# A change to a kernel

A Trainium2 kernel in raw Bass. Each change is traced through the code before it is run; then its result is given, and at the end why.

## The kernel

This version passes the check below. Parts that the changes do not touch are left out, as marked.

~~~python
from contextlib import ExitStack
import concourse.bass as bass
from concourse import mybir
F32 = mybir.dt.float32
I32 = mybir.dt.int32
U32 = mybir.dt.uint32
BF16 = mybir.dt.bfloat16
ALU = mybir.AluOpType
ACT = mybir.ActivationFunctionType
AX = mybir.AxisListType
ds = bass.ds
P = 128
EPS = 1e-5
DT_MID, DT_HALF = (0.1 + 0.001) / 2.0, (0.1 - 0.001) / 2.0
SHARP = 0.5
# ... lines 16 to 19 left out
SEG = 10
# ... lines 21 to 25 left out
def model_kernel(nc, x, W_dt_t, b_dt, W_bc_t, A_log, D_param, gate_t, fc1_t, fc1_b, mult_t, fc2_t,
                 fc2_b, s_fc1_t, s_fc1_b, s_mult, s_fc2_t, s_fc2_b, out):
    NB, T, D = x.shape
    N = A_log.shape[1]
    E, F = mult_t.shape[1], mult_t.shape[0]
    FS = s_mult.shape[0]
    TOK = NB * T
    TILES = TOK // P
# ... lines 34 to 55 left out
    with ExitStack() as ctx:
        def sb(name, shape, dt=F32):
            return ctx.enter_context(nc.sbuf_tensor(name, shape, dt))
        phase_sems = []
        phase_no = [0]
        def sem(name):
            phase_sems.append(nc.alloc_semaphore(f"{name}_of{phase_no[0]}"))
            return phase_sems[-1]
# ... lines 64 to 67 left out
        def wait(eng, signal, count):
            if not isinstance(count, int) or count > 0:
                eng.wait_ge(signal, count)
# ... lines 71 to 93 left out
        bank = ctx.enter_context(nc.psum_tensor("bank", [P, 8, 512], F32))
# ... lines 95 to 107 left out
        KS = FS // P
        GN = CH = GT * P
        LOGITS_AT = KD * E * 2 * F
        all_logits = arena_dt[:, LOGITS_AT:LOGITS_AT + TILES * (E + 1)].rearrange("p (i e) -> p i e", e=E + 1)
        with ExitStack() as part:
            def sb(name, shape, dt=F32):
                return part.enter_context(nc.sbuf_tensor(name, shape, dt))
            a_neg = sb("a_neg", [P, KD, N])
            c_tok = sb("c_tok", [P, TILES, N])
# ... lines 117 to 120 left out
            def first_stage(order, held):
# ... lines 122 to 124 left out
                def kept_at(j):
                    return ds(order[j] % (2 * held) * (GT * P), GT * P)
                weights_part = ExitStack()
                def sb(name, shape, dt=F32):
                    return weights_part.enter_context(nc.sbuf_tensor(f"{name}_in{held}", shape, dt))
# ... lines 130 to 135 left out
                def sb(name, shape, dt=F32):
                    return load_part.enter_context(nc.sbuf_tensor(f"{name}_in{held}", shape, dt))
# ... lines 138 to 148 left out
                parked = sems("parked")
# ... lines 150 to 161 left out
                with nc.Block() as block:
                    @block.sync
                    def _(sp):
# ... lines 165 to 170 left out
                        def load(g, c):
                            sp.dma_start(xin[c][:], group_rows(x_rows, order[g])).then_inc(x_loaded[c], 16)
                        for c in range(4):
                            load(c, c)
                        def store_bc(j, c):
                            sp.wait_ge(bc_kept, j + 1)
                            sp.dma_start(bc_rows[:, ds(order[j] * CH, CH)], bc[c][:]).then_inc(bc_sent[c], 16)
                        def park(j):
# ... lines 179 to 181 left out
                            at = kept_at(j)
                            sp.dma_start(x_parked[:, :, at], xs[:, :, at]).then_inc(parked[j % 2], 16)
                            sp.dma_start(dt_parked[:, :, at], dts[:, :, at]).then_inc(parked[j % 2], 16)
                        def step(it, c, g):
# ... lines 186 to 190 left out
                            sp.dma_start(group_rows(x_skip, order[g]), xin[c][:]).then_inc(skip_stored[c], 16)
# ... lines 192 to 253 left out
                    def _(dve):
# ... lines 255 to 281 left out
                        def keep_c(j):
                            dve.wait_ge(c_turned, j + 1)
                            dve.tensor_copy(c_tok[:, ds(order[j] * GT, GT), :],
# ... lines 285 to 307 left out
                    def _(pe):
                        pe.wait_ge(c_made, 10)
                        pe.wait_ge(c_loaded, 80)
                        def turn(g, s):
                            pe.wait_ge(xn_made, g + 1)
                            wait(pe, xT_written, g)
                            for k in range(KD):
                                for i in range(GT):
                                    last = pe.transpose(bank[:, 5 + k, i:GT * P:GT], xn[s][:, i, k * P:(k + 1) * P],
                                                        ident[:])
                            last.then_inc(xn_turned, 1)
# ... lines 319 to 338 left out
                        def step(it, c, g):
                            s = c % 2
                            turn(g, s)
# ... lines 342 to 351 left out
                    def _(act):
                        act.wait_ge(c_loaded, 80)
                        act.activation(a_neg[:], a_neg[:], ACT.Tanh, scale=SHARP / (A_HALF + 1e-8)).then_inc(c_a, 1)
                        act.wait_ge(c_a, 1)
                        act.activation(a_neg[:], a_neg[:], ACT.Exp, scale=A_HALF / SHARP).then_inc(c_a, 1)
# ... lines 357 to 360 left out
                        def normalise(g, c):
# ... lines 362 to 366 left out
                            for i in range(GT):
                                last = act.activation(xn[s][:, i, :], xin[c][:, i, :], ACT.Identity, bias=off[s][:, i:i + 1],
                                                      scale=rstd[s][:, i:i + 1])
                            last.then_inc(xn_made, 1)
                        def copy_xT(g):
# ... lines 372 to 374 left out
                            act.activation(xs[:, :, kept_at(g)], bank[:, 5:7, :], ACT.Copy).then_inc(xT_written, 1)
                        def logs(j, s):
# ... lines 377 to 379 left out
                            act.activation(bc[j % 4][:], bank[0:2 * N, 4, :], ACT.Copy).then_inc(bc_kept, 1)
# ... lines 381 to 383 left out
                            for e in range(KD):
                                last = act.activation(mag[s][:, e, :], bank[:, 2 * s + e, :], ACT.Abs, bias=bdt[:, e:e + 1])
                            last.then_inc(mag_made, 1)
                            act.wait_ge(mag_made, j + 1)
                            act.activation(mag[s][:], mag[s][:], ACT.Exp, scale=-1.0).then_inc(e_made, 1)
                            act.wait_ge(e_made, j + 1)
                            act.activation(mag[s][:], mag[s][:], ACT.Ln, bias=one_col[:, 0:1]).then_inc(l_made, 1)
# ... lines 391 to 399 left out
                        logs(GROUPS - 2, 0)
                        logs(GROUPS - 1, 1)
                load_part.close()
                end_phase()
                weights_part.close()
            first_stage(list(range(2 * KEEP, GROUPS)) + list(range(2 * KEEP)), KEEP)
            held = KEEP * T
            gT4 = arena_x[:, 0:KD * held].rearrange("p (k b t) -> p k b t", k=KD, b=KEEP)
            dtT4 = arena_dt[:, 0:KD * held].rearrange("p (k b t) -> p k b t", k=KD, b=KEEP)
            fast_part = ExitStack()
            def sb(name, shape, dt=F32):
                return fast_part.enter_context(nc.sbuf_tensor(name, shape, dt))
            TB = T // P
            TH = T // 2
            STATES = 3
            state = [sb(f"state{s}", [P, KD, T]) for s in range(STATES)]
            BUFS = 3
# ... lines 417 to 423 stand in the diff
            sgate = sb("sgate", [P, KD, E])
            sbx = sb("sbx", [P, 2 * KS])
            stats = sb("stats2", [P, GT, 6])
            meanvar = [sb(f"meanvar2_{s}", [P, GT, 2]) for s in range(2)]
            rstd = [sb(f"rstd2_{s}", [P, GT]) for s in range(2)]
            minus_mean = sb("minus_mean2", [P, GT])
            off = [sb(f"off2_{s}", [P, GT]) for s in range(2)]
            free_x, free_dt = [KD * held], [KD * held]
            def in_arena(arena, free, words):
                at = free[0]
                free[0] += words
                assert free[0] <= KD * TOK
                return arena[:, at:at + words]
            tanh_z = in_arena(arena_x, free_x, KD * T).rearrange("p (k t) -> p k t", k=KD)
            xnT = [in_arena(arena_x, free_x, KD * GN).rearrange("p (k t) -> p k t", k=KD) for _ in range(2)]
            xn2 = [in_arena(arena_x, free_x, GT * D).rearrange("p (i d) -> p i d", i=GT) for _ in range(2)]
            y_acc.append(in_arena(arena_dt, free_dt, TB * D).rearrange("p (t d) -> p t d", t=TB))
            sw1 = in_arena(arena_dt, free_dt, KD * 2 * FS).rearrange("p (k f) -> p k f", k=KD)
            HIDS = 3
            hid = [in_arena(arena_dt, free_dt, 2 * GN).rearrange("p (h t) -> p h t", h=2) for _ in range(HIDS)]
            assert free_dt[0] <= LOGITS_AT
# ... lines 445 to 460 stand in the diff
            batch_loaded = sems("batch_loaded", 2)
            s_loaded, pads_made = sem("s_loaded"), sem("pads_made")
            st_made, ag_made, ep_made, mean_turned, rs_made, off_made = [sem(n) for n in (
                "st_made", "ag_made", "ep_made", "mean_turned", "rs_made", "off_made")]
            xn2_made, xn2_turned, xnT_made, logits_done, logits_kept = [sem(n) for n in (
                "xn2_made", "xn2_turned", "xnT_made", "logits_done", "logits_kept")]
            gate_done, x_done, gate_kept, x_kept = [sem(n) for n in ("gate_done", "x_done", "gate_kept", "x_kept")]
            xn2_stored, hid_stored = sems("xn2_stored"), sems("hid_stored", HIDS)
            UNITS = NB * N
            EARLY_SLOTS = EARLY * KS
            MEASURED, ROOTED, NORMALISED, TURNED, COPIED, FIRST_SLOT = 10, 12, 11, 11, 12, 12
            def group_at(j, after):
                g = (j - after) // KS
                return [g] if (j - after) % KS == 0 and 0 <= g < EARLY else []
            def slot_at(j):
                q = j - FIRST_SLOT
                return [q] if 0 <= q < EARLY_SLOTS else []
            with nc.Block() as block:
                @block.scalar
                def _(act):
                    act.preload_act_table_set("exp_and_others")
                    def clamp_dt(b):
                        if b >= KEEP:
                            act.wait_ge(batch_loaded[b % 2], 32 * ((b - KEEP) // 2 + 1))
                        dt_b = dtT4[:, :, b % KEEP, :]
                        act.activation(dt_b, dt_b, ACT.Tanh, bias=tanh_bias[:, 0:1],
                                       scale=SHARP / (DT_HALF + 1e-8)).then_inc(dt_tanh, 1)
                    def make_dt(b):
                        act.wait_ge(dt_tanh, b + 1)
                        dt_b = dtT4[:, :, b % KEEP, :]
                        act.activation(dt_b, dt_b, ACT.Identity, bias=dt_mid[:, 0:1],
                                       scale=DT_HALF / SHARP).then_inc(dt_made, 1)
                    def tanhs(j):
                        b, n = j // N, j % N
                        if n == 0:
                            act.wait_ge(dt_made, b + 1)
                        wait(act, decay_made, 2 * j)
                        for k in range(KD):
                            last = act.activation(tanh_z[:, k, :], dtT4[:, k, b % KEEP, :], ACT.Tanh, scale=a_neg[:, k, n:n + 1])
                        last.then_inc(tanh_made, 1)
                    def exps(j, k):
# ... lines 502 to 517 stand in the diff
                        if n == 0:
                            wait(act, sq_summed, b - 1)
                            onto = sq[b % 2]
                        else:
                            before_last = (j - 2) // N * (N - 1) + (j - 2) % N
                            wait(act, sq_made, before_last)
                            onto = sq_one[j % 2]
                        act.activation(onto[:], state[j % STATES][:, :, 0:T:SEG], ACT.Square).then_inc(sq_taken, 1)
                    def keep_gate(q):
# ... lines 527 to 532 stand in the diff
                            wait(act, x_done, KS * (g - 1))
                            wait(act, logits_done, g - 1)
                        act.activation(xnT[g % 2][:, k, :], bank[:, SHARED, :], ACT.Copy).then_inc(xnT_made, 1)
                    clamp_dt(0)
                    make_dt(0)
                    tanhs(0)
                    exps(0, 0)
                    exps(0, 1)
                    for j in range(UNITS):
                        b, n = j // N, j % N
                        if j + 1 < UNITS:
                            tanhs(j + 1)
                            exps(j + 1, 0)
                        for g in group_at(j, COPIED):
# ... lines 547 to 555 stand in the diff
                        for g in group_at(j, COPIED):
                            copy_xnT(g, 1)
                        if n == 3 and b + 1 < NB:
# ... lines 559 to 568 stand in the diff
                    def times_dt(b, k):
                        pool.wait_ge(dt_made, b + 1)
                        g_b = gT4[:, k, b % KEEP, :]
                        pool.tensor_tensor(g_b, g_b, dtT4[:, k, b % KEEP, :], ALU.mult).then_inc(g_made, 1)
                    def add_square(j):
                        b, n = j // N, j % N
                        pool.wait_ge(sq_taken, j + 1)
                        if n > 0:
                            wait(pool, sq_made, b * (N - 1) + n - 1)
                            pool.tensor_tensor(sq[b % 2][:], sq[b % 2][:], sq_one[j % 2][:], ALU.add).then_inc(sq_made, 1)
                    def rstds(g):
                        c = g % 2
                        pool.wait_ge(ag_made, g + 1)
                        wait(pool, xn2_made, g - 1)
                        pool.tensor_scalar(rstd[c][:], meanvar[c][:, :, 1], EPS, None, ALU.add).then_inc(ep_made, 1)
                        pool.wait_ge(ep_made, g + 1)
                        pool.tensor_scalar(minus_mean[:], meanvar[c][:, :, 0], -1.0, None, ALU.mult).then_inc(mean_turned, 1)
                        pool.tensor_tensor(rstd[c][:], rstd[c][:], minus_half[:].to_broadcast([P, GT]), ALU.pow)\
                            .then_inc(rs_made, 1)
                        pool.wait_ge(mean_turned, g + 1)
                        pool.wait_ge(rs_made, g + 1)
                        pool.tensor_tensor(off[c][:], minus_mean[:], rstd[c][:], ALU.mult).then_inc(off_made, 1)
                    def normalise(g):
                        pool.wait_ge(off_made, g + 1)
                        wait(pool, xn2_turned, KD * (g - 1))
                        wait(pool, xn2_stored[g % 2], 16 * (g // 2))
                        for i in range(GT):
# ... lines 596 to 609 stand in the diff
                        for hf in range(2):
                            here = slice(hf * TH, (hf + 1) * TH)
                            pool.wait_ge(b_loaded[j % BUFS], 16 * (j // BUFS + 1))
                            wait(pool, turned, BY_PE * (j - STATES) + (2 if hf == 0 else BY_PE))
                            wait(pool, sq_taken, j - STATES + 1)
                            if n == 0 and hf == 0:
                                pool.wait_ge(g_made, KD * (b + 1))
                            pool.tensor_tensor(
                                state[j % STATES][:, :, here], gT4[:, :, b % KEEP, here],
                                b_all[j % BUFS][:, here].unsqueeze(1).to_broadcast([P, KD, TH]), ALU.mult).then_inc(u_made, 1)
                        if j > 1:
# ... lines 621 to 647 stand in the diff
                                    bank[:, TURN + (BY_PE * j + q) % 2, i * D + k * P:i * D + (k + 1) * P],
                                    state[j % STATES][:, k, t // GT * CH + t % GT:(t // GT + 1) * CH:GT], ident[:])
                        last.then_inc(turned, 1)
                    def add_squares(b):
                        pe.wait_ge(sq_made, (N - 1) * (b + 1))
                        wait(pe, norms_checked, b)
                        wait(pe, xnT_made, KD * min(EARLY, 2 * b))
                        wait(pe, logits_kept, min(EARLY, 2 * b - 1))
                        for k in range(KD):
                            last = pe.matmul(norms_in_psum, ones[:], sq[b % 2][:, k, :], start=(k == 0), stop=(k == KD - 1))
                        last.then_inc(sq_summed, 1)
                    def fc1(q, h):
                        g, i = q // KS, q % KS
                        if h == 0:
                            pe.wait_ge(xnT_made, KD * (g + 1))
                            wait(pe, x_kept, q)
                        else:
                            pe.wait_ge(gate_kept, q + 1)
                        for k in range(KD):
                            last = pe.matmul(bank[:, FC, :], sw1[:, k, (FS, 0)[h] + i * P:(FS, 0)[h] + (i + 1) * P],
                                             xnT[g % 2][:, k, :], start=(k == 0), stop=(k == KD - 1))
                        last.then_inc((gate_done, x_done)[h], 1)
# ... lines 670 to 675 left out
                        last.then_inc(logits_done, 1)
                    def turn_xn2(g, k):
                        pe.wait_ge(xn2_made, g + 1)
                        wait(pe, xnT_made, KD * g + k)
                        wait(pe, logits_kept, g)
                        wait(pe, norms_checked, (KS * g + TURNED) // N)
                        for i in range(GT):
                            last = pe.transpose(bank[:, SHARED, i * P:(i + 1) * P], xn2[g % 2][:, i, k * P:(k + 1) * P], ident[:])
                        last.then_inc(xn2_turned, 1)
                    pe.wait_ge(s_loaded, 48)
                    for j in range(UNITS):
                        turn(j, 0)
                        turn(j, 1)
                        if j > 0 and j % N == 0:
                            add_squares(j // N - 1)
                        for q in slot_at(j):
                            fc1(q, 0)
                        for g in group_at(j, TURNED):
# ... lines 694 to 700 stand in the diff
                            fc1(q, 1)
                            if q % KS == 1:
                                logits(q // KS)
                    add_squares(NB - 1)
                @block.vector
                def _(dve):
                    dve.memset(in_bounds[:], 1.0).then_inc(bounds_clear, 1)
                    dve.wait_ge(bounds_clear, 1)
                    def check(b):
                        dve.wait_ge(sq_summed, b + 1)
                        dve.scalar_tensor_tensor(in_bounds[:], norms_in_psum, NORM2_SURE,
                                                 in_bounds[:], ALU.is_le, ALU.min).then_inc(norms_checked, 1)
                        dve.wait_ge(norms_checked, b + 1)
                    dve.wait_ge(dt_made, 1)
                    dve.tensor_tensor(gT4[:, 0, 0, :], gT4[:, 0, 0, :], dtT4[:, 0, 0, :], ALU.mult).then_inc(g_made, 1)
                    def scan(j, k):
                        dve.wait_ge(decay_made, 2 * j + k + 1)
                        dve.wait_ge(u_made, 2 * (j + 1))
                        h = state[j % STATES][:, k, :]
# ... lines 720 to 730 stand in the diff
                                c_tok[:, b * TB + t, n:n + 1], y_acc[b % ACCS][:, t, :], ALU.mult, ALU.add)
# ... lines 732 to 739 stand in the diff
                        wait(dve, off_made, g - 1)
# ... lines 741 to 752 stand in the diff
                        dve.tensor_copy(all_logits[:, g * GT:(g + 1) * GT, 0:E],
                                        bank[:, SHARED, 0:GT * (E + 1)].rearrange("p (i e) -> p i e", e=E + 1)[:, :, 0:E])\
                           .then_inc(logits_kept, 1)
                    for j in range(UNITS):
                        b, n = j // N, j % N
                        scan(j, 0)
                        if j > 0:
                            add_y(j - 1, 0)
# ... lines 761 to 779 stand in the diff
                    check(NB - 1)
                    dve.tensor_reduce(all_in[:], in_bounds[:], AX.X, ALU.min).then_inc(checked, 1)
                    dve.wait_ge(checked, 1)
                    dve.tensor_scalar(out_of_bounds[:], all_in[:], 0.5, None, ALU.is_lt).then_inc(checked, 1)
                    dve.wait_ge(checked, 2)
                @block.sync
                def _(sp):
                    def rows_of(t, b):
                        return t[b * T:(b + 1) * T, :].rearrange("(h p i) d -> p h i d", p=P, i=GT)
                    def halves(buf):
                        return buf[:].rearrange("p (h i) d -> p h i d", i=GT)
                    def load(b):
                        c = b % ACCS
                        wait(sp, acc_stored[c], 16 * (b // ACCS))
                        if b >= ACCS:
# ... lines 795 to 802 stand in the diff
                        wait(sp, u_made, 2 * (j - BUFS + 1))
                        sp.dma_start(b_all[j % BUFS][:], bc_rows[n, b * T:(b + 1) * T].partition_broadcast(P))\
                          .then_inc(b_loaded[j % BUFS], 16)
                    def load_batch(b):
                        c = b % KEEP
                        sp.wait_ge(scanned, 2 * N * (b - KEEP + 1))
                        wait(sp, batch_loaded[b % 2], 32 * ((b - KEEP) // 2))
                        sp.dma_start(gT4[:, :, c, :], x_parked[:, :, c * T:(c + 1) * T]).then_inc(batch_loaded[b % 2], 16)
                        sp.dma_start(dtT4[:, :, c, :], dt_parked[:, :, c * T:(c + 1) * T]).then_inc(batch_loaded[b % 2], 16)
                    def store_xn2(g):
                        sp.wait_ge(xn2_made, g + 1)
                        sp.dma_start(group_rows(x_norm, g), xn2[g % 2]).then_inc(xn2_stored[g % 2], 16)
                    def store_hid(q):
                        sp.wait_ge(gate_kept, q + 1)
                        sp.wait_ge(x_kept, q + 1)
                        sp.dma_start(hid_rows[q], hid[q % HIDS]).then_inc(hid_stored[q % HIDS], 16)
                    for j in range(BUFS):
                        load_b(j)
# ... lines 821 to 825 left out
                    with nc.allow_non_contiguous_dma(reason="small constants, once"):
                        sp.dma_start(sbx[:], s_fc1_b.rearrange("(k p) -> p k", p=P)).then_inc(s_loaded, 16)
                    LATER = 5
                    for j in range(BUFS, UNITS + FIRST_SLOT + 2 + LATER + KS):
                        if j < UNITS:
# ... lines 831 to 835 left out
                        if j >= 2 * N and (j - 2 * N) % N == LATER and j // N - 2 + ACCS < NB:
                            load(j // N - 2 + ACCS)
                        for g in group_at(j - LATER, NORMALISED + 1):
                            store_xn2(g)
                        for q in slot_at(j - LATER - 1):
                            store_hid(q)
                    for c in range(ACCS):
                        sp.wait_ge(acc_stored[c], 16 * len(range(c, NB, ACCS)))
                    for c in range(2):
                        sp.wait_ge(xn2_stored[c], 16 * len(range(c, EARLY, 2)))
                    for c in range(HIDS):
                        sp.wait_ge(hid_stored[c], 16 * len(range(c, EARLY_SLOTS, HIDS)))
# ... lines 848 to 850 left out
            with nc.If(rescaled > 0):
# ... lines 852 to 856 left out
                with nc.Block() as block:
                    @block.scalar
                    def _(act):
                        act.preload_act_table_set("exp_and_others")
                        for b in range(NB):
                            dt_b = dtT4[:, :, b, :]
                            act.activation(dt_b, dt_b, ACT.Tanh, bias=tanh_bias[:, 0:1],
                                           scale=SHARP / (DT_HALF + 1e-8)).then_inc(whole_tanh, 1)
                            act.wait_ge(whole_tanh, b + 1)
                            act.activation(dt_b, dt_b, ACT.Identity, bias=dt_mid[:, 0:1],
                                           scale=DT_HALF / SHARP).then_inc(whole_dt, 1)
# ... lines 868 to 875 left out
                def sb(name, shape, dt=F32):
                    return scan_part.enter_context(nc.sbuf_tensor(name, shape, dt))
# ... lines 878 to 888 left out
                scale = sb("scale", [P, NB])
# ... lines 890 to 907 left out
                with nc.Block() as block:
# ... lines 909 to 932 left out
                    def _(act):
                        act.preload_act_table_set("exp_and_others")
                        def body(it, s, seg, L):
# ... lines 936 to 939 left out
                            act.activation(z, z, ACT.Exp, scale=DA_HALF / SHARP).then_inc(dA_made[s], 1)
# ... lines 941 to 967 left out
                    def _(dve):
# ... lines 969 to 972 left out
                        def body(it, s, seg, L):
                            at = ds(seg * SEG, L)
                            uu, cc = rows(u, L), rows(hc, L)
                            dve.wait_ge(b_spread, seg + 1)
                            for k in range(KD):
                                for half_no in range(2):
                                    n0 = half_no * HN
                                    last = dve.tensor_tensor(
                                        uu[:, k, n0:n0 + HN], gT[:, k, :, at].unsqueeze(1).to_broadcast([P, HN, NB, L]),
# ... lines 982 to 1003 left out
                            dve.reciprocal(scale[:], norm[:]).then_inc(inv_made, 1)
                            dve.wait_ge(inv_made, seg + 1)
                            dve.tensor_scalar(scale[:], scale[:], NORM_MAX, 1.0, ALU.mult, ALU.min).then_inc(scale_made, 1)
                            dve.wait_ge(scale_made, seg + 1)
                            dve.tensor_tensor(u3[:, :, :, 0], grid(h0), scale[:].unsqueeze(1).to_broadcast([P, R, NB]),
# ... lines 1009 to 1024 left out
                            for k in range(KD):
                                last = dve.tensor_reduce(gT[:, k, :, at], cc[:, k].rearrange("p n b t -> p b t n"), AX.X,
# ... lines 1027 to 1033 left out
                def sb(name, shape, dt=F32):
                    return turn_part.enter_context(nc.sbuf_tensor(name, shape, dt))
# ... lines 1036 to 1040 left out
                with nc.Block() as block:
# ... lines 1042 to 1051 left out
                    def _(act):
                        def body(i):
                            wait(act, y_turned, i)
                            act.activation(ycp[:], xT[:, :, ds(i * P, P)], ACT.Copy).then_inc(y_copied, 1)
# ... lines 1056 to 1076 left out
                def sb(name, shape, dt=F32):
                    return early_part.enter_context(nc.sbuf_tensor(name, shape, dt))
                sgate, sw1 = sb("egate", [P, KD, E]), sb("ew1", [P, KD, 2 * FS])
                sbx = sb("esbx", [P, 2 * KS])
                x2, xn2, xnT = sb("ex2", [P, GT, D]), sb("exn2", [P, GT, D]), sb("exnT", [P, KD, GN])
                hid = sb("ehid", [P, 2, GN])
                stats, meanvar, rstd = sb("estats", [P, GT, 6]), sb("emeanvar", [P, GT, 2]), sb("erstd", [P, GT])
                minus_mean, off = sb("eminus_mean", [P, GT]), sb("eoff", [P, GT])
                s_loaded, pads_made, x2_loaded, xn2_stored, hid_stored = [sem(n) for n in (
# ... lines 1086 to 1088 left out
                logits_done, logits_kept, gate_done, x_done, gate_kept, x_kept = [sem(n) for n in (
                    "elogits", "elogits_kept", "egate_done", "ex_done", "egate_kept", "ex_kept")]
                with nc.Block() as block:
                    @block.sync
                    def _(sp):
                        sp.dma_start(sgate[:], gate_t.rearrange("(k p) e -> p k e", p=P)).then_inc(s_loaded, 16)
                        sp.dma_start(sw1[:], s_fc1_t.rearrange("(k p) f -> p k f", p=P)).then_inc(s_loaded, 16)
                        with nc.allow_non_contiguous_dma(reason="small constants, once"):
                            sp.dma_start(sbx[:], s_fc1_b.rearrange("(k p) -> p k", p=P)).then_inc(s_loaded, 16)
                        for g in range(EARLY):
# ... lines 1099 to 1103 left out
                            for q in range(KS * g, KS * g + KS):
                                sp.wait_ge(gate_kept, q + 1)
                                sp.wait_ge(x_kept, q + 1)
                                sp.dma_start(hid_rows[q], hid[:]).then_inc(hid_stored, 16)
                                sp.wait_ge(hid_stored, 16 * (q + 1))
# ... lines 1109 to 1122 left out
                    def _(dve):
                        dve.wait_ge(s_loaded, 48)
                        for g in range(EARLY):
# ... lines 1126 to 1138 left out
                            for q in range(KS * g, KS * g + KS):
                                i = q % KS
                                dve.wait_ge(x_done, q + 1)
                                wait(dve, hid_stored, 16 * q)
                                dve.tensor_scalar(hid[:, 1, :], bank[:, 1, :], sbx[:, i:i + 1], None, ALU.add).then_inc(x_kept, 1)
                    @block.scalar
                    def _(act):
                        for g in range(EARLY):
# ... lines 1147 to 1149 left out
                            for i in range(GT):
                                last = act.activation(xn2[:, i, :], x2[:, i, :], ACT.Identity, bias=off[:, i:i + 1],
                                                      scale=rstd[:, i:i + 1])
                            last.then_inc(xn2_made, 1)
                            act.wait_ge(xn2_turned, g + 1)
                            wait(act, x_done, KS * g)
                            wait(act, logits_done, g)
                            act.activation(xnT[:], bank[:, 4:6, :], ACT.Copy).then_inc(xnT_made, 1)
                            for q in range(KS * g, KS * g + KS):
                                act.wait_ge(gate_done, q + 1)
                                wait(act, hid_stored, 16 * q)
                                act.activation(hid[:, 0, :], bank[:, 0, :], ACT.Copy).then_inc(gate_kept, 1)
                    @block.tensor
                    def _(pe):
                        pe.wait_ge(s_loaded, 48)
                        for g in range(EARLY):
# ... lines 1166 to 1178 left out
                            for q in range(KS * g, KS * g + KS):
# ... lines 1180 to 1185 left out
                                wait(pe, x_kept, q)
# ... lines 1187 to 1189 left out
                                last.then_inc(x_done, 1)
                early_part.close()
                end_phase()
        with ExitStack() as part:
            def sb(name, shape, dt=F32):
                return part.enter_context(nc.sbuf_tensor(name, shape, dt))
# ... lines 1196 to 1203 left out
            def sb(name, shape, dt=F32):
                return route_part.enter_context(nc.sbuf_tensor(name, shape, dt))
# ... lines 1206 to 1214 left out
            HIDS = 4
            hid = [sb(f"hidr{c}", [P, 2, GN])[:, :, :] for c in range(HIDS - 1)]
            hid.append(arena_x[:, late + 5 * GD:late + 6 * GD].rearrange("p (h t) -> p h t", h=2))
# ... lines 1218 to 1231 left out
            def chosen_like(at):
                return arena_x[:, at:at + CHOSEN].rearrange("p (i k e) -> p i k e", i=GT, k=TOPK)
# ... lines 1234 to 1253 left out
            HK, COLS = GK // 2, E * RING_COLS
# ... lines 1255 to 1261 left out
            def in_b2(shape, parts=P, dt=F32):
                at, words = room[0], 1
# ... lines 1264 to 1267 left out
                return b2[0:parts, at:at + words]
# ... lines 1269 to 1282 left out
            def in_left(words, parts):
                at = left_at[0]
                left_at[0] += words
                assert left_at[0] <= KD * TOK
                return arena_x[0:parts, at:at + words]
# ... lines 1288 to 1299 left out
            hid_loaded, late_stored = sems("hid_loaded", HIDS), sems("late_stored")
# ... lines 1301 to 1309 left out
            gate_done, x_done, gate_kept, x_kept, gelu_made, glu_made, o_done, rows_in, acc_made = [
                sem(n) for n in ("gate_done", "x_done", "gate_kept", "x_kept", "gelu_made", "glu_made",
# ... lines 1312 to 1328 left out
            def ring_free(eng, q):
                p = q - HIDS
# ... lines 1331 to 1335 left out
            with nc.Block() as block:
                @block.sync
                def _(sp):
# ... lines 1339 to 1345 left out
                    def store_late(e):
                        sp.wait_ge(gate_kept, e + 1)
                        sp.wait_ge(x_kept, e + 1)
                        sp.dma_start(hid_rows[EARLY_SLOTS + e], late_hid[e % 2]).then_inc(late_stored[e % 2], 16)
                    def load_hid(q):
# ... lines 1351 to 1354 left out
                        sp.dma_start(hid[q % HIDS], hid_rows[q]).then_inc(hid_loaded[q % HIDS], 16)
# ... lines 1356 to 1446 left out
                def _(pe):
                    def turn(n):
                        pe.wait_ge(xn2_made, n + 1)
                        wait(pe, xnT_made, n)
                        for k in range(KD):
                            for i in range(GT):
                                last = pe.transpose(bank[:, 4 + k, i * P:(i + 1) * P], xn2[:, i, k * P:(k + 1) * P], ident[:])
                        last.then_inc(xn2_turned, 1)
# ... lines 1455 to 1491 left out
                    def fc1(e):
# ... lines 1493 to 1495 left out
                        for h, bank_no, done, kept in ((FS, 0, gate_done, gate_kept), (0, 1, x_done, x_kept)):
# ... lines 1497 to 1516 left out
                    for s in range(SLOTS_ALL):
                        for n in late_at(s, 1):
                            turn(n)
# ... lines 1520 to 1540 left out
                def _(act):
# ... lines 1542 to 1544 left out
                    def normalise(n):
# ... lines 1546 to 1548 left out
                        for i in range(GT):
                            last = act.activation(xn2[:, i, :], x2[n % 2][:, i, :], ACT.Identity,
                                                  bias=off[:, i:i + 1], scale=rstd[:, i:i + 1])
                        last.then_inc(xn2_made, 1)
                    def copy_xnT(n):
                        act.wait_ge(xn2_turned, n + 1)
                        wait(act, logits_done, n)
                        wait(act, x_done, KS * n)
                        act.activation(xnT[:], bank[:, 4:6, :], ACT.Copy).then_inc(xnT_made, 1)
                    def keep_fc1(e):
# ... lines 1559 to 1561 left out
                        act.activation(late_hid[e % 2][:, 0, :], bank[:, 0, :], ACT.Copy).then_inc(gate_kept, 1)
                        act.wait_ge(x_done, e + 1)
                        act.activation(late_hid[e % 2][:, 1, :], bank[:, 1, :], ACT.Identity, bias=sb1[:, i:i + 1])\
                           .then_inc(x_kept, 1)
                    def rows_into(j, p):
# ... lines 1567 to 1570 left out
                        act.activation(bank[:, (6, 2)[p], :].rearrange("p (i d) -> p i d", i=2),
                                       xm[j % 2][:, 2 * p:2 * p + 2, :], ACT.Copy).then_inc(rows_in, 1)
                    def one_hot(g, h):
# ... lines 1574 to 1577 left out
                        for m in range(HK):
                            last = act.activation(slot_hot[h][:, m, :], number[:, 0:P], ACT.Abs, scale=-1.0,
                                                  bias=slot_block[g % 4][:, 0, h * HK + m:h * HK + m + 1])
                        last.then_inc(distances, 1)
                        act.wait_ge(distances, 2 * g + h + 1)
                        for m in range(HK):
                            at = h * HK + m
                            last = act.activation(slot_hot[h][:, m, :], slot_hot[h][:, m, :], ACT.Relu,
                                                  scale=minus_no[g % 4][:, at:at + 1], bias=choice_no[g % 4][:, at:at + 1])
                        last.then_inc(slots_hot, 1)
                    def gelu(q):
                        i = q % KS
                        act.wait_ge(hid_loaded[q % HIDS], 16 * (q // HIDS + 1))
                        act.activation(hid[q % HIDS][:, 0, :], hid[q % HIDS][:, 0, :], ACT.Gelu,
                                       bias=sb1[:, KS + i:KS + i + 1]).then_inc(gelu_made, 1)
                    def load_b1(m):
                        at = ds(m * B1P, B1P)
                        act.dma_start(b1[:, at], b1_row[at].partition_broadcast(P)).then_inc(w_loaded, 16)
# ... lines 1596 to 1598 left out
                    for s in range(SLOTS_ALL):
# ... lines 1600 to 1619 left out
                        if 1 <= s <= W2N:
                            at = ds((s - 1) * W2P, W2P)
                            act.dma_start(w2[:, :, at], w2_rows[:, :, at]).then_inc(w2_loaded, 16)
                        if W2N < s < W2N + W1N:
                            at = ds((s - W2N - 1) * W1P, W1P)
                            act.dma_start(w1[:, :, at], w1_rows[:, :, at]).then_inc(w_loaded, 16)
# ... lines 1626 to 1641 left out
                    at = ds(last_w1, W1P)
                    act.dma_start(w1[:, :, at], w1_rows[:, :, at]).then_inc(late_loaded, 16)
# ... lines 1644 to 1647 left out
                def _(dve):
# ... lines 1649 to 1732 left out
                    def glu(q):
# ... lines 1734 to 1736 left out
                        dve.tensor_tensor(sglu[j % 2][:, i, :], hid[q % HIDS][:, 0, :], hid[q % HIDS][:, 1, :], ALU.mult)\
# ... lines 1738 to 1844 left out
            def sb(name, shape, dt=F32):
                return exp_part.enter_context(nc.sbuf_tensor(name, shape, dt))
# ... lines 1847 to 1850 left out
            hid = [sb(f"hid{s}", [P, 2 * F]) for s in range(2)]
# ... lines 1852 to 1872 left out
            with nc.Block() as block:
# ... lines 1874 to 1981 left out
                def _(act):
                    act.preload_act_table_set("gelu_and_others")
                    def xT_copy(c, j):
# ... lines 1985 to 1987 left out
                        act.activation(xgT[s][:], bank[:, s, 0:D].rearrange("p (k t) -> p k t", k=KD), ACT.Copy)\
                           .then_inc(xgT_made, 1)
                    def gelu(c, j):
# ... lines 1991 to 1993 left out
                        act.activation(act_g[s][:], hid[s][:, F:2 * F], ACT.Gelu).then_inc(gelu_made, 1)
# ... lines 1995 to 1997 left out
                    def step(it, c, j):
# ... lines 1999 to 2003 left out
                        act.activation(gluT[s][:], bank[:, 4 + s, 0:F].rearrange("p (k t) -> p k t", t=P), ACT.Copy)\
# ... lines 2005 to 2009 left out
                def _(dve):
# ... lines 2011 to 2016 left out
                    def add_bias(c, j):
# ... lines 2018 to 2021 left out
                        dve.tensor_tensor(hid[s][:], bank[:, 2 + s, :], b1[:, ds(e_no * (2 * F), 2 * F)],
                                          ALU.add).then_inc(hid_made, 1)
                    def gate_glu(c, j):
# ... lines 2025 to 2028 left out
                        dve.tensor_tensor(glu[s][:], hid[s][:, 0:F], act_g[s][:], ALU.mult).then_inc(glu_made, 1)
# ... lines 2030 to 2099 left out
~~~

## The check

Each version is built for the chip and then run in the instruction-level simulator with its race detector on. The run must end, and the outputs must be finite and agree with the reference within bounds. A version can fail by a data race, a semaphore race, a deadlock, NaN or inf, wrong values, a read of memory that it has not written, or a refusal by the build. The simulator fills memory that was never written with NaN and refuses most reads of bytes that still belong to an earlier tile.

## Change 1, to the kernel above

~~~diff
--- before.py
+++ after.py
@@ -417,7 +417,6 @@
             b_all = [sb(f"b_all{s}", [P, T]) for s in range(BUFS)]
             sq = [sb(f"state_sq{s}", [P, KD, NORMS]) for s in range(2)]
             sq_one = [sb(f"sq_one{s}", [P, KD, NORMS]) for s in range(2)]
-            scaled = [sb(f"scaled{s}", [P, 3 * D]) for s in range(2)]
             ACCS = 3
             y_acc = [sb(f"y_acc{s}", [P, TB, D]) for s in range(2)]
             all_in = sb("all_in", [P, 1])
@@ -445,16 +444,14 @@
             def decay(k):
                 return bank[:, 2 * k:2 * k + 2, :].rearrange("p b t -> p (b t)")
             TURN, FC, SHARED = 4, 6, 7
-            STEPS = ((0, 1), (2, 3), (4, 5), (6,), (7,))
-            ON_DVE, ON_ACT = (0, 1, 4), (2, 3)
-            BY_DVE, BY_ACT, BY_PE = len(ON_DVE), len(ON_ACT), len(STEPS)
+            STEPS = ((0, 1), (2, 3), (4, 5), (6, 7))
+            BY_PE = len(STEPS)
             norms_in_psum = bank[:, SHARED, 64:64 + NORMS]
             tanh_made, decay_made, u_made = sem("z_tanh"), sem("decay_made"), sem("u_made")
             b_loaded = sems("b_loaded", BUFS)
             scanned, turned, y_added, sq_made, sq_summed = (
                 sem("scanned"), sem("turned"), sem("y_added"), sem("sq_made"), sem("sq_summed"))
             sq_taken = sem("sq_taken")
-            y_scaled, scaled_in = sem("y_scaled"), sem("scaled_in")
             norms_checked, bounds_clear, checked = sem("norms_checked"), sem("bounds_clear"), sem("checked")
             acc_loaded, acc_stored = sems("acc_loaded", ACCS), sems("acc_stored", ACCS)
             dt_tanh, dt_made, g_made = sem("dt_tanh"), sem("dt_made"), sem("g_made")
@@ -502,16 +499,6 @@
                         act.wait_ge(tanh_made, j + 1)
                         wait(act, scanned, 2 * (j - 1) + k + 1)
                         act.activation(decay(k), tanh_z[:, k, :], ACT.Exp, scale=DA_HALF / SHARP).then_inc(decay_made, 1)
-                    def scale_y(j, q):
-                        b, n = j // N, j % N
-                        act.wait_ge(turned, BY_PE * j + q + 1)
-                        wait(act, scaled_in, 16 * (j - 1))
-                        for i, t in enumerate(STEPS[q]):
-                            at = (t - 4) * D
-                            last = act.activation(scaled[j % 2][:, at:at + D],
-                                                  bank[:, TURN + (BY_PE * j + q) % 2, i * D:(i + 1) * D], ACT.Copy,
-                                                  scale=c_tok[:, b * TB + t, n:n + 1])
-                        last.then_inc(y_scaled, 1)
                     def square(j):
                         b, n = j // N, j % N
                         act.wait_ge(scanned, 2 * (j + 1))
@@ -527,6 +514,11 @@
                         act.wait_ge(gate_done, q + 1)
                         wait(act, hid_stored[q % HIDS], 16 * (q // HIDS))
                         act.activation(hid[q % HIDS][:, 0, :], bank[:, FC, :], ACT.Copy).then_inc(gate_kept, 1)
+                    def keep_x(q):
+                        i = q % KS
+                        act.wait_ge(x_done, q + 1)
+                        act.activation(hid[q % HIDS][:, 1, :], bank[:, FC, :], ACT.Identity, bias=sbx[:, i:i + 1])\
+                           .then_inc(x_kept, 1)
                     def copy_xnT(g, k):
                         act.wait_ge(xn2_turned, KD * g + k + 1)
                         if k == 0:
@@ -547,9 +539,8 @@
                             copy_xnT(g, 0)
                         for q in slot_at(j - 1):
                             keep_gate(q)
-                        if j > 0:
-                            scale_y(j - 1, 2)
-                            scale_y(j - 1, 3)
+                        for q in slot_at(j - 2):
+                            keep_x(q)
                         if j + 1 < UNITS:
                             exps(j + 1, 1)
                         square(j)
@@ -559,10 +550,9 @@
                             clamp_dt(b + 1)
                         if n == 4 and b + 1 < NB:
                             make_dt(b + 1)
-                    scale_y(UNITS - 1, 2)
-                    scale_y(UNITS - 1, 3)
                     for q in slot_at(UNITS - 1):
                         keep_gate(q)
+                        keep_x(q)
                 @block.gpsimd
                 def _(pool):
                     pool.memset(all_logits, -3.0e38).then_inc(pads_made, 1)
@@ -596,14 +586,6 @@
                             last = pool.tensor_scalar(xn2[g % 2][:, i, :], y_acc[g // 2 % ACCS][:, g % 2 * GT + i, :],
                                                       rstd[g % 2][:, i:i + 1], off[g % 2][:, i:i + 1], ALU.mult, ALU.add)
                         last.then_inc(xn2_made, 1)
-                    def add_scaled(j):
-                        b, n = j // N, j % N
-                        if n == 0:
-                            pool.wait_ge(acc_loaded[b % ACCS], 16 * (b // ACCS + 1))
-                        pool.wait_ge(y_scaled, BY_ACT * (j + 1))
-                        wait(pool, scaled_in, 16 * j)
-                        pool.dma_start(y_acc[b % ACCS][:, 4:7, :], scaled[j % 2][:].rearrange("p (t d) -> p t d", t=3),
-                                       accum_op=ALU.add).then_inc(scaled_in, 16)
                     times_dt(0, 1)
                     for j in range(UNITS):
                         b, n = j // N, j % N
@@ -621,27 +603,16 @@
                             add_square(j - 2)
                         if n in (6, 7) and b + 1 < NB:
                             times_dt(b + 1, n - 6)
-                        if j > 2:
-                            add_scaled(j - 3)
                         for g in group_at(j, ROOTED):
                             rstds(g)
                             normalise(g)
-                    for j in range(UNITS - 3, UNITS):
-                        if j >= UNITS - 2:
-                            add_square(j)
-                        add_scaled(j)
+                    add_square(UNITS - 2)
+                    add_square(UNITS - 1)
                 @block.tensor
                 def _(pe):
                     def turn(j, q):
                         pe.wait_ge(scanned, 2 * (j + 1))
-                        if q == 0:
-                            wait(pe, y_scaled, BY_ACT * j)
-                        elif q == 1:
-                            wait(pe, y_added, BY_DVE * j)
-                        elif q == 4:
-                            pe.wait_ge(y_scaled, BY_ACT * j + 1)
-                        else:
-                            pe.wait_ge(y_added, BY_DVE * j + q - 1)
+                        wait(pe, y_added, BY_PE * j + q - 1)
                         for i, t in enumerate(STEPS[q]):
                             for k in range(KD):
                                 last = pe.transpose(
@@ -694,7 +665,6 @@
                             turn_xn2(g, 0)
                         turn(j, 2)
                         turn(j, 3)
-                        turn(j, 4)
                         for g in group_at(j, TURNED):
                             turn_xn2(g, 1)
                         for q in slot_at(j):
@@ -720,11 +690,10 @@
                         dve.tensor_tensor_scan(h, decay(k), h, 0.0, ALU.mult, ALU.add).then_inc(scanned, 1)
                     def add_y(j, q):
                         b, n = j // N, j % N
-                        order = ON_DVE.index(q)
-                        if n == 0 and order == 0:
+                        if n == 0 and q == 0:
                             dve.wait_ge(acc_loaded[b % ACCS], 16 * (b // ACCS + 1))
                         dve.wait_ge(turned, BY_PE * j + q + 1)
-                        wait(dve, y_added, BY_DVE * (j - 1) + order + 1)
+                        wait(dve, y_added, BY_PE * (j - 1) + q + 1)
                         for i, t in enumerate(STEPS[q]):
                             last = dve.scalar_tensor_tensor(
                                 y_acc[b % ACCS][:, t, :], bank[:, TURN + (BY_PE * j + q) % 2, i * D:(i + 1) * D],
@@ -732,8 +701,7 @@
                         last.then_inc(y_added, 1)
                     def measure(g):
                         b = g // 2
-                        dve.wait_ge(y_added, BY_DVE * N * (b + 1))
-                        dve.wait_ge(scaled_in, 16 * N * (b + 1))
+                        dve.wait_ge(y_added, BY_PE * N * (b + 1))
                         for i in range(GT):
                             dve.bn_stats(stats[:, i, :], y_acc[b % ACCS][:, g % 2 * GT + i, :]).then_inc(st_made, 1)
                         dve.wait_ge(st_made, GT * (g + 1))
@@ -741,12 +709,6 @@
                         for i in range(GT):
                             last = dve.bn_aggr(meanvar[g % 2][:, i, :], stats[:, i, :])
                         last.then_inc(ag_made, 1)
-                    def keep_x(q):
-                        i = q % KS
-                        dve.wait_ge(x_done, q + 1)
-                        wait(dve, hid_stored[q % HIDS], 16 * (q // HIDS))
-                        dve.tensor_scalar(hid[q % HIDS][:, 1, :], bank[:, FC, :], sbx[:, i:i + 1], None, ALU.add)\
-                           .then_inc(x_kept, 1)
                     def keep_logits(g):
                         dve.wait_ge(logits_done, g + 1)
                         dve.wait_ge(pads_made, 1)
@@ -761,19 +723,16 @@
                             add_y(j - 1, 1)
                         scan(j, 1)
                         if j > 0:
-                            add_y(j - 1, 4)
+                            add_y(j - 1, 2)
+                            add_y(j - 1, 3)
                         if n == 1 and b > 0:
                             check(b - 1)
-                        for q in slot_at(j - 1):
-                            keep_x(q)
                         for g in group_at(j, MEASURED):
                             measure(g)
                         for g in group_at(j, FIRST_SLOT + 3):
                             keep_logits(g)
-                    for q in ON_DVE:
+                    for q in range(BY_PE):
                         add_y(UNITS - 1, q)
-                    for q in slot_at(UNITS - 1):
-                        keep_x(q)
                     for g in range(EARLY):
                         if KS * g + FIRST_SLOT + 3 >= UNITS:
                             keep_logits(g)
@@ -795,8 +754,7 @@
                             sp.wait_ge(xn2_made, 2 * (b - ACCS + 1))
                         sp.dma_start(halves(y_acc[c]), rows_of(x_skip, b)).then_inc(acc_loaded[c], 16)
                     def store(b):
-                        sp.wait_ge(y_added, (b + 1) * (N * BY_DVE))
-                        sp.wait_ge(scaled_in, 16 * N * (b + 1))
+                        sp.wait_ge(y_added, (b + 1) * (N * BY_PE))
                         sp.dma_start(rows_of(x_mid, b), halves(y_acc[b % ACCS])).then_inc(acc_stored[b % ACCS], 16)
                     def load_b(j):
                         b, n = j // N, j % N
~~~

### Trace

1. Inventory, in diff order.
- Drops `scaled` (SBUF). `STEPS` goes from five to four, `BY_PE` = 4; `BY_DVE`, `BY_ACT`, `ON_DVE`, `ON_ACT`, `y_scaled` and `scaled_in` go.
- Scalar: `scale_y` goes; `keep_x` arrives (reads PSUM bank 6, writes `hid`, increments `x_kept`), called after `keep_gate` under `slot_at(j - 2)` and once at the tail.
- Gpsimd: `add_scaled` goes; the last two `add_square` calls stay, written out.
- Tensor: `turn` has one wait on `y_added`; the fifth call goes.
- Vector: `add_y` covers q = 0..3; `measure` no longer waits on `scaled_in`; `keep_x` leaves.
- Sync: `store` waits on `y_added` only.

2. Are the turning banks (4 and 5) still guarded? `turn(j, q)` writes bank 4 + (4j+q)%2, and the previous user is turn number 4j+q-2. Its reader is the add with that number, so the count needed is 4j+q-1, exactly `BY_PE * j + q - 1`. First trip: q=0 gives -1 and q=1 gives 0, both skipped on banks that this phase has not used yet; q=2 gives 1. At j=12, q=0 needs 47, which is `add_y(11, 2)`. The vector engine increments in index order, and each increment rides on an add. This closes.

3. `STEPS` (6, 7) has i = 0, 1 and columns i*D. The other steps already put pairs in one bank, so the shape is unchanged. All eight tiles are covered once.

4. Is `state` overwritten early? Pool waits on `turned` for `BY_PE * (j - STATES) + 2` for the first half. Steps 0 and 1 carry t = 0..3, which are the first-half tokens, so 2 suffices. The second half waits for all 4. At j=3 these are 2 and 4. `sq_taken` guards the squares. Closed.

5. `y_acc`: tiles 4 to 6 were accumulated by DMA and are now added by the vector engine. `add_y` waits `BY_PE * (j - 1) + q + 1`, so the previous add of the same tiles has completed. `acc_loaded` is waited at n=0, q=0 and precedes the rest on that queue. `measure` and `store` wait for 4N(b+1), all adds of the batch. With the DMA gone, the `scaled_in` waits have nothing left to protect.

6. `keep_x` on Scalar: `activation` Identity with `bias=sbx[:, i:i + 1]`, PSUM to SBUF in fp32, is a form the engine takes (func(scale * in + bias)). The removed wait on `hid_stored` also stands in `keep_gate(q)`, which comes earlier on the same engine. `s_loaded` for `sbx` is waited by Tensor before any `fc1`, and `x_done` carries that order. No unguarded access appears here.

7. Does the place of `keep_x` fit the single bank FC = 6? Both halves of `fc1` write it: `fc1(q, 0)` has `wait(pe, x_kept, q)`, and `fc1(q, 1)` waits `gate_kept` q+1. So the order forced is fc1(0,0), keep_gate(0), fc1(0,1), keep_x(0), fc1(1,0), keep_gate(1).
The Scalar order by hand, with FIRST_SLOT = 12:
- j=13: `slot_at(12)` = [0] gives keep_gate(0); `slot_at(11)` is empty.
- j=14: `slot_at(13)` = [1] gives keep_gate(1), then `slot_at(12)` = [0] gives keep_x(0).
Thus keep_gate(1) stands before keep_x(0), the reverse of what the bank needs.

8. Following those waits. keep_gate(1) opens with `act.wait_ge(gate_done, 2)`. The second `gate_done` increment comes only from fc1(1,0), at Tensor j=13. That call waits `x_kept` >= 1. The first `x_kept` increment comes only from keep_x(0), behind keep_gate(1) on the Scalar queue. ScalarE's queue is strict FIFO in the Trainium skill's PSUM page, and a wait halts the block's later instructions in any case. In the old code Vector ran keep_x at `slot_at(j - 1)`, independent of the Scalar queue, so the cycle is new.

9. Is the point reached, or does something stop earlier? For slot 0: fc1(0,0) waits x_kept 0, which is skipped, and `xnT_made` KD, supplied by the two copies at Scalar j=12. keep_gate(0) at j=13 comes after exps(14,0), which needs scanned 27, scan(13,0); that in turn needs adds of unit 11 and turns up to (11,3), whose y_added need is 46, add_y(11,1), in Vector j=12. fc1(0,1) at the end of Tensor j=12 gets gate_kept 1. Tensor j=13 then reaches fc1(1,0) and stops. Scalar j=14 passes exps(15,0), needing scanned 29 from scan(14,0), and stops at keep_gate(1).

10. Could q=1 be absent? `if q % KS == 1` requires KS of at least 2 for any logits, so EARLY_SLOTS = EARLY * KS contains slot 1 for any EARLY of 1 or more. The value of EARLY is in lines left out, but `group_at` and the phase's `xn2` stores have a purpose only if it is at least 1. Times_dt at n = 6, 7 requires N of at least 8, so with two or more batches UNITS exceeds 14.

11. Remaining places. The tail issues keep_gate(q) then keep_x(q) for `slot_at(UNITS - 1)`, but the loop's last `slot_at(j - 2)` covers only UNITS - 3. If slot UNITS - 2 existed, its keep_x would be missing; this lies beyond the stop. Pool's tail squares UNITS-2 and UNITS-1 follow the loop's last, `add_square(j - 2)` = UNITS-3, so the set is complete.

12. Weighing. The bank, state and accumulator guards hold with the new counts, so no race is met earlier. The cycle keep_gate(1), fc1(1,0), keep_x(0), back to keep_gate(1) holds on every schedule, as it follows from fixed program orders. Scalar and Tensor should stop near unit 14, then Vector at scan(15,1), which needs exps(15,1). The forecast is a deadlock.

Verdict before the run: it deadlocks (chance of passing: 3 in 100).

### Result

The version deadlocked.

~~~text
DeadlockException: Deadlock detected!
simulate(): machine quiescent with 15 timeline(s) still parked — deadlock:
  Core 0: PE waits for ACT, ACT waits for PE.
  The program has branches, so an instruction said to be still to come may never run.
  Core 0: PE is stuck at I-4038 (Matmult, kernel.py:638): x_kept_of1 (Sem144) is 0 and must be >= 1. ACT I-1841 (Activation, kernel.py:520) would add 1, but comes 1 instruction after I-1839, where ACT is stuck; 50 more instructions would add to it.
  Core 0: ACT is stuck at I-1839 (Activation, kernel.py:516): gate_done_of1 (Sem141) is 1 and must be >= 2. PE I-4039 (Matmult, kernel.py:638) would add 1, but comes 1 instruction after I-4038, where PE is stuck; 50 more instructions would add to it.
  Core 0: DVE is stuck at I-6280 (EventSemaphore, just before kernel.py:698): turned_of1 (Sem109) is 54 and must be >= 55. PE I-4045 (Matmult, kernel.py:618) would add 1, but comes 6 instructions after I-4038, where PE is stuck; 201 more instructions would add to it.
  Core 0: PL is stuck at I-2959 (EventSemaphore, just before kernel.py:599): turned_of1 (Sem109) is 54 and must be >= 56. PE I-4045 (Matmult, kernel.py:618) would add 1, but 
~~~

## Trying a fix

Steps 7 and 8 found it: PE's `x_kept_of1`, 0 where 1 is needed, is `fc1(1, 0)`; ACT's `gate_done_of1`, 1 of 2, is `keep_gate(1)` ahead of `keep_x(0)`. The message is cut in PL's line. Pairing both calls under `slot_at(j - 1)` also supplies step 11's missing slot.

~~~diff
--- before.py
+++ after.py
@@ -540,5 +540,4 @@
                         for q in slot_at(j - 1):
                             keep_gate(q)
-                        for q in slot_at(j - 2):
                             keep_x(q)
                         if j + 1 < UNITS:
~~~

`keep_x(q)` now precedes `keep_gate(q + 1)` and every later `copy_xnT`, which a mere swap in one unit would not give. It waits for `fc1(q, 1)`, behind `turn(j - 1, 3)` and perhaps `turn_xn2(g, 1)`; those need `add_y(j - 1, 1)` and `copy_xnT(g, 0)`, neither behind the new call. The tail covers the last slot. The risk is a later cycle or race that the early stop hid, likely small. Chance of passing: 88 in 100.

The patched version passed the check.

The run confirms the pairing: no wait is left unmet and no race shows (the patched version was not run on a chip). It cures the fault and keeps `keep_x` on Scalar. It gives up the trip between `keep_gate(q)` and `keep_x(q)`, so `exps(j + 1, 1)` now queues behind a wait for `fc1(q, 1)` in the same trip. That a swap alone would fail was not run.

## Why change 1 failed

The rule that decides the case is in the code's waits: one bank, `FC`, takes gate and x results in turn, so one engine that empties both has to issue them in that same turn. The Trainium skill's PSUM page gives ScalarE's queue as strict FIFO. Before the change `keep_x` stood on Vector, whose queue did not hold it behind `keep_gate`. A chip would hang too, since the semaphore waits cannot be satisfied (not run).

The trace in hindsight. The forecast of a deadlock was right, and steps 7 and 8 decided it.

Step 12 is false in "then Vector at scan(15,1)". Vector stops sooner, in `add_y(13, 2)`, needing `turned` 4·13 + 3 = 55 against 54.

Step 10 inferred `EARLY` from left-out lines; the result settles that slot 1 exists. Step 11's missing `keep_x` is borne out by the counts: 1 + 1 + 50 = 52 additions to `gate_done`, but 0 + 1 + 50 = 51 to `x_kept`. The patched version supplies that call, since `keep_x` now follows each `keep_gate`. What its absence alone does was not run.

To carry over. When a PSUM evacuation moves to an engine that already evacuates the same bank, write out that engine's issue order across neighbouring trips against the waits of the producer, and check that the loop's shifted index plus its tail covers every slot.
